# Two-stage attention with a gated residual and a top-two mixture of experts

A Trainium2 kernel in raw Bass, and a series of changes to it. Each change is traced through the code, then its result is given.

The kernel first projects pairs of 128-row tiles of `x` and the context to keys, queries and values, with float32 operands split into a high and a low f32r part and three matmuls per product. Two attention phases follow, then interpolation of the result, a gated residual, normalisation and a top-two router that scatters rows into expert slots in DRAM. A last loop runs over 8 experts, each with two weight matrices and a Gelu between them, in chunks of 128 hidden columns. PE makes all products in eight hand-assigned PSUM banks, the scalar engine writes most of the high parts and the activations, DVE most of the low parts and the routing arithmetic, and gpsimd the constants, some low parts and the indirect DMAs. Each engine has its own instruction stream, and named semaphores with explicit counts are what orders them.

## The inputs

The reference program's inputs, by name, type and shape:

~~~text
x: float32 [1, 2048, 256]
ctx_1024: float32 [1, 1601, 256]
g_xattn: float32 [1]
g_ffn: float32 [1]
L0_xattn_Wq_c: float32 [256, 256]
L0_xattn_bq_c: float32 [256]
L0_xattn_Wk_s: float32 [256, 256]
L0_xattn_bk_s: float32 [256]
L0_xattn_Wv_s: float32 [256, 256]
L0_xattn_bv_s: float32 [256]
L0_xattn_Wq_s: float32 [256, 256]
L0_xattn_bq_s: float32 [256]
L0_xattn_Wk_c: float32 [256, 256]
L0_xattn_bk_c: float32 [256]
L0_xattn_Wv_c: float32 [256, 256]
L0_xattn_bv_c: float32 [256]
L0_xattn_Wg: float32 [256, 512]
L0_xattn_bg: float32 [256]
L0_ffn_Wg: float32 [256, 8]
L0_ffn_W1: float32 [8, 256, 1024]
L0_ffn_b1: float32 [8, 1024]
L0_ffn_W2: float32 [8, 1024, 256]
L0_ffn_b2: float32 [8, 256]
~~~

## The kernel

This version passes the check below. Parts that the changes do not touch are left out, as marked.

~~~python
import concourse.bass as bass
from concourse import mybir
from contextlib import ExitStack, contextmanager
P = 128
D = 256
DC = D // P
E = 8
HID = 1024
HC = HID // P
CAP = 512
CT = CAP // P
L = 2048
LT = L // P
C = 1601
CTX = -(-C // P)
CREM = C - (CTX - 1) * P
XPAIRS, CPAIRS = LT // 2, -(-CTX // 2)
CKEYS = C + 1
BANK = 512
ROW = D + 3
SKIP = 1 << 20
SCALE = 1.0 / 16
STEP = L // P
LN_EPS = 1e-5
class Tile:
    def __init__(self, i, half, p):
        self.i, self.half, self.p = i, half, p
# ... lines 28 to 30 left out
    def back(self, d):
        p = (self.p - d) % 2
        return Tile(self.i - d, self.half - (d + p - self.p) // 2, p)
# ... lines 34 to 51 left out
def program(nc, x, ctx_in, g_xattn, g_ffn, Wq_c, bq_c, Wk_s, bk_s, Wv_s, bv_s, Wq_s, bq_s, Wk_c, bk_c,
# ... lines 53 to 55 left out
    ALU, ACT, AX = mybir.AluOpType, mybir.ActivationFunctionType, mybir.AxisListType
    stack = ExitStack()
    with stack:
# ... lines 59 to 64 left out
        def at(name, offset, shape, dt=f32):
            return nc.alloc_sbuf_tensor_at(name, shape, dt, offset=offset)
# ... lines 67 to 70 left out
        def sb(name, shape, dt=f32):
            return at(name, region(size(shape)), shape, dt)
# ... lines 73 to 79 left out
        def sem(name):
            return stack.enter_context(nc.semaphore(name))
# ... lines 82 to 99 left out
        tT = [[at(f"tT_{s}{p}", o + (2 * p + n) * 2 * D * 4, [P, DC, 2 * P], f32r) for n, s in enumerate(("high", "low"))] for p in range(2)]
        assert o + 8 * D * 4 <= r_work + 2 * L * 4 + 2 * LT * P * 4
        r_xres = region(2 * D * 4)
        tin = [sb("tin0", [P, 2, D]), at("tin1", r_xres, [P, 2, D])]
        x_all = at("x_all", r_vsub, [P, LT, D], f32)
        w_raw = at("w_raw", r_ksub, [P, 6, DC, D], f32)
        wg_raw = at("wg_raw", r_ksub + 6 * DC * D * 4, [P, DC, 2 * D], f32)
        wgT = sb("wgT", [P, 2 * DC, 2, D], f32r)
        ident = sb("ident", [P, P])
        before, every = sb("before", [P, P], f32r), sb("every", [P, P], f32r)
        upper = at("upper", r_vchar + 2048, [P, P])
        ones = at("ones_raw", r_vchar + 1024 + 512, [P, P])
        one = sb("one", [P, 1])
        tent = sb("tent", [P, P])
        tdist = sb("tdist", [P, P])
        tabs = sb("tabs", [P, P])
        tidx = at("tidx", r_vchar, [P, P], i32)
        VECS = E * HC + 4 * DC
        vec_rows = at("vec_rows", r_qsub + 1024, [VECS, P])
        vec_cols = sb("vec_cols", [P, VECS])
        b1c = vec_cols[:, 0:E * HC].rearrange("p (e c) -> p e c", c=HC)
        bias_cols = vec_cols[:, E * HC:VECS].rearrange("p (n c) -> p n c", c=DC)
# ... lines 122 to 165 left out
        lg = sb("lg", [P, E])
        lmax = sb("lmax", [P, 2])
        pe_ = sb("pe_", [P, E])
        psm = sb("psm", [P, 2])
        prob = sb("prob", [P, E])
        best = sb("best", [P, 8])
        besti = sb("besti", [P, 8], u32)
        bestf = sb("bestf", [P, 8])
        wsum = sb("wsum", [P, 2])
        oneh = sb("oneh", [P, 2, E], f32r)
        slot0 = sb("slot0", [P, E, CT])
        counts = sb("counts", [P, 2, E])
        rank = sb("rank", [P, 2, E])
        over = sb("over", [P, 2, E])
        slotf = sb("slotf", [P, 2])
        sloti = [sb(f"sloti{p}", [P, 2], u32) for p in range(2)]
        place = inside(r_kchar, r_ksub)
        w1_raw = [place(f"w1_raw{p}", [P, DC, HID]) for p in range(2)]
        w2_raw = [place(f"w2_raw{p}", [P, HC, D]) for p in range(2)]
# ... lines 185 to 202 left out
        sub_rows = nc.dram_tensor("sub_rows", [CTX * P + 1, D], f32, kind="Internal").ap()
        routed = nc.dram_tensor("routed", [2 * E * CAP, ROW], f32, kind="Internal").ap()
        bank = [stack.enter_context(nc.psum_tensor(f"bank{b}", [P, BANK], f32)) for b in range(8)]
        scores, ptb, obank, misc = bank[0:4], bank[4:6], bank[6], bank[7]
        names = {}
        def s(name):
            if name not in names:
                names[name] = sem(name)
            return names[name]
        def then_wait(eng, ins, name, count):
            ins.then_inc(s(name), 1)
            eng.wait_ge(s(name), count)
        RANK_STEPS, CHOICE_STEPS, NORM_STEPS = 5, 6, 2
# ... lines 216 to 219 left out
        XFIRST = 4
        UNITS = 8
        VEC_LOADS, CONSTS = 5, 6
        def unit_bank(u):
            return bank[(u + 4) % 8]
        def unit_in(u):
            return unit_bank(u)[:].rearrange("p (c o) -> p c o", c=DC)
        def unit_out(u, part):
            return wT[u][:, :, part] if u < 6 else wgT[:, (u - 6) * DC:(u - 5) * DC, part]
        T_BANK, K_BANK, Q_BANK, V_BANK = ((bank[4 + n], bank[n]) for n in range(4))
# ... lines 230 to 245 left out
        def wait_pair_of_two_before(eng, name, ph, u):
            if not (isinstance(u.i, int) and u.i < 2):
                eng.wait_ge(s(f"{ph}_{name}"), u.i - 1)
            elif ph == "c":
                eng.wait_ge(s(f"x_{name}"), XPAIRS - 1 + u.i)
        GROUPS_A = [range(4 * g, 4 * g + 4) for g in range(4)]
        GROUPS_B = [range(3 * g, 3 * g + 3) for g in range(3)] + [range(9, CTX)]
        CHUNKS_A = [(BANK * c, BANK) for c in range(4)]
        SLICE = CKEYS // 4 // 2 * 2
        CHUNKS_B = [(0, CKEYS - 3 * SLICE)] + [(CKEYS - (4 - c) * SLICE, SLICE) for c in (1, 2, 3)]
        AHEAD = HC - 2
        def ysum(c):
            return bank[c][:, 0:D]
# ... lines 259 to 261 left out
        def _(sp):
# ... lines 263 to 279 left out
            def load_context(u):
                wait_pair_of_two_before(sp, "T", "c", u)
                sp.dma_start(tin[u.p][:], ctx_in[0, bass.ds(u.i * 2 * P, 2 * P)].rearrange("(a p) d -> p a d", p=P)).then_inc(s(f"tin_in{u.p}"), 16)
# ... lines 283 to 302 left out
            def load_tile(t):
                wait(sp, s("base"), t.i - 1)
                sp.dma_start(xres[t.p][:], x[0, bass.ds(t.i * P, P)]).then_inc(s(f"xres_in{t.p}"), 16)
                wait(sp, s("interp"), t.i)
                sp.dma_start(subwin[:], sub_rows[bass.ds(t.i * (C // STEP), P)]).then_inc(s("subwin_in"), 16)
            load_tile(Tile(0, 0, 0))
            sp.wait_ge(s("a_pv"), CTX)
# ... lines 310 to 315 left out
            def load_bias(t):
                wait(sp, s("yb"), CT * (t.i - 1))
                sp.dma_start(b2r[:, t.p], b2[bass.ds(t.i, 1)].broadcast_to([P, D])).then_inc(s(f"b2_in{t.p}"), 16)
            def load_expert(t):
                sp.wait_ge(s("w1_split"), (t.i - 1) * HC)
                wait(sp, s("w2_split"), (t.i - 2) * HC)
                sp.dma_start(w1_raw[t.p][:], W1[bass.ds(t.i, 1)].rearrange("a (c p) h -> p (a c) h", p=P)).then_inc(s(f"w_in{t.p}"), 16)
                sp.dma_start(w2_raw[t.p][:], W2[bass.ds(t.i, 1)].rearrange("a (c p) d -> p (a c) d", p=P)).then_inc(s(f"w_in{t.p}"), 16)
                load_bias(t)
            sp.wait_ge(s("b_pv"), LT)
# ... lines 326 to 330 left out
            for p in range(2):
                sp.wait_ge(s(f"y_out{p}"), 16 * CT * E // 2)
        @block.gpsimd
        def _(gp):
            def apart(name, count):
                gp.wait_ge(s(name), count)
                gp.sem_inc(s("g_passed"), 1)
            gp.memset(ident[:], 0.0)
            gp.memset(zrow[:], 0.0)
            gp.memset(one[:], 1.0)
            gp.memset(ones[:], 1.0).then_inc(s("g_fill"), 1)
            gp.wait_ge(s("g_fill"), 1)
            gp.affine_select(out=ident[:], in_=ident[:], compare_op=ALU.not_equal, fill=1.0, base=0,
                             pattern=[[-1, P]], channel_multiplier=1)
            gp.affine_select(out=upper[:], in_=ones[:], compare_op=ALU.is_gt, fill=0.0, base=0,
                             pattern=[[1, P]], channel_multiplier=-1).then_inc(s("ident"), 1)
            gp.memset(mhalf[:], -0.5)
            gp.iota(ztok[:], pattern=[[1, CT]], base=L, channel_multiplier=CT)
            gp.iota(tidx[:], pattern=[[2 * C, P]], base=C + L, channel_multiplier=-2 * L)
            gp.iota(ie[:, 0:E], pattern=[[1, E]], base=0, channel_multiplier=0)
            gp.iota(ie[:, E:2 * E], pattern=[[CAP, E]], base=0, channel_multiplier=0)
            gp.iota(slot_i[:], pattern=[[CAP, E], [P, CT]], base=0, channel_multiplier=1)
            gp.iota(tok_i[:], pattern=[[0, 1]], base=0, channel_multiplier=1).then_inc(s("g_iota"), 1)
            gp.wait_ge(s("g_iota"), 1)
            gp.tensor_copy(zrow[:, :, ROW - 1], ztok[:]).then_inc(s("zrow"), 1)
            for v in (0, 1):
                gp.tensor_scalar(base_e[:, v], ie[:, E:2 * E], float(v * E * CAP), None, ALU.add)
                gp.tensor_scalar(full_e[:, v], ie[:, E:2 * E], float(v * E * CAP + CAP), None, ALU.add)
                gp.tensor_scalar(counts[:, v], ie[:, E:2 * E], float(v * E * CAP), None, ALU.add)
            gp.tensor_copy(iota_e[:], ie[:, 0:E])
            gp.tensor_copy(slot0[:], slot_i[:])
            gp.tensor_copy(every[:], ones[:])
            gp.wait_ge(s("ident"), 1)
            gp.tensor_copy(before[:], upper[:])
            gp.tensor_copy(token[:], tok_i[:])
            gp.tensor_scalar(tdist[:], tidx[:], 1.0 / (2 * L), None, ALU.mult).then_inc(s("g_consts"), 1)
            def deviations(u):
                gp.wait_ge(s("vpe"), u.i + 1)
                gp.tensor_tensor(rstd[:, u.p], vpe[:, u.p], mhalf[:, 0:2], ALU.pow).then_inc(s("rstd"), 1)
            tiles(gp, 0, XPAIRS, deviations)
            def split_queries(src, t, ph):
                q = src[:, bass.ds(t.i, 1)].rearrange("p a c l -> p (a c) l")
                if not (isinstance(t.i, int) and t.i < 2):
# ... lines 374 to 383 left out
            def residual_parts(j):
# ... lines 385 to 389 left out
                gp.wait_ge(s(f"xres_in{j.p}"), 16 * (j.half + 1))
                gp.tensor_tensor(base[:], subt[:], xres[j.p][:], ALU.add).then_inc(s("base"), 1)
            def inverse_deviation(j):
                gp.wait_ge(s("vpe1"), j.i + 1)
                gp.tensor_tensor(rs1[:, 1:2], rs1[:, 0:1], mhalf[:, 0:1], ALU.pow).then_inc(s("rs1"), 1)
            def route(j):
                apart("slots", j.i + 1)
                for v in range(2):
                    gp.indirect_dma_start(out=routed, out_offset=bass.IndirectOffsetOnAxis(ap=sloti[j.p][:, v:v + 1], axis=0),
                                          in_=row[j.p][:], in_offset=None,
                                          bounds_check=2 * E * CAP - 1, oob_is_err=False).then_inc(s(f"routed_out{j.p}"), 16)
            def b_step(t, cur=True, old=True, older=True, weights=False):
                if cur:
                    split_queries(qchar, t.ahead(1), "b")
                if old:
                    residual_parts(t.back(2))
                if weights:
                    split_first_weights(t.i - 4)
                if old:
                    inverse_deviation(t.back(2))
                if older:
                    route(t.back(3))
# ... lines 412 to 448 left out
            def expert(t, first=False, last=False):
                if not last:
                    gather(t.ahead(1))
                if not first:
                    w1_low(t, HC - 1)
                for hc in range(HC - 1):
                    if hc == 1 and not first:
                        add_rows(t.back(1))
                    if not last:
                        w1_low(t.ahead(1), hc)
# ... lines 459 to 469 left out
        @block.scalar
        def _(act):
            act.dma_start(x_all[:, 0:XFIRST], xv[:, 0:XFIRST]).then_inc(s("x_first"), 16)
            def weights_high(u):
                act.wait_ge(s("wt_T"), u + 1)
                act.activation(unit_out(u, 0), unit_in(u), ACT.Copy).then_inc(s("wt_high"), 1)
            for u in range(4):
                weights_high(u)
            act.wait_ge(s("g_consts"), 1)
            def proj_step(cur, old):
                if cur:
                    ph, u, n = cur
                    act.wait_ge(s(f"{ph}_T"), u.i + 1)
                    act.activation(tT[u.p][0][:, :, 0:n * P], T_BANK[u.p][:].rearrange("p (c l) -> p c l", c=DC)[:, :, 0:n * P],
                                   ACT.Copy).then_inc(s(f"{ph}_tT_high"), 1)
                    if not old:
                        for u in range(4, UNITS):
                            weights_high(u)
                if old:
                    ph, j, n = old
                    kd, vd, qd, bn = (kchar, vchar, qchar, 0) if ph == "x" else (ksub, vsub, qsub, 2)
                    if ph == "x" and isinstance(j.i, int) and j.i == 0:
                        act.wait_ge(s("vec_T"), 1)
                        act.activation(vec_cols[:], V_BANK[1][:, 0:VECS], ACT.Copy).then_inc(s("vec_cols"), 1)
                        act.wait_ge(s("vec_cols"), 1)
                    act.wait_ge(s(f"{ph}_mm"), j.i + 1)
                    if ph == "c" and isinstance(j.i, int) and j.i == 0:
                        act.wait_ge(s("empty_in"), 16 * 2 * E)
                    for oc in range(DC):
                        cols = slice(oc * 2 * P, oc * 2 * P + n * P)
                        m = act.activation(kd[0][:, oc, bass.ds(j.i * 2 * P, n * P)], K_BANK[j.p][:, cols], ACT.Identity,
                                           bias=bias_cols[:, bn + 1, oc:oc + 1])
                    m.then_inc(s(f"{ph}_high_k"), 1)
                    for oc in range(DC):
                        cols = slice(oc * 2 * P, oc * 2 * P + n * P)
                        act.activation(qd[:, bass.ds(j.i * 2, n), oc], Q_BANK[j.p][:, cols].rearrange("p (a l) -> p a l", a=n), ACT.Identity,
                                       bias=bias_cols[:, bn, oc:oc + 1])
                    act.activation(vd[:, bass.ds(j.i * 2, n), 0:D], V_BANK[j.p][:, 0:n * D].rearrange("p (a d) -> p a d", a=n),
                                   ACT.Copy).then_inc(s(f"{ph}_high_kqv"), 1)
            pairs(act, proj_step)
            act.wait_ge(s("consts_in"), CONSTS * 16)
            act.activation(tgains[:], gains[:], ACT.Tanh).then_inc(s("tgains"), 1)
            def high(t, g, ph, groups):
                n = len(groups[g])
                act.wait_ge(s(f"{ph}_T{g % 2}"), 2 * t.i + g // 2 + 1)
                act.activation(pt[0][:, groups[g][0]:groups[g][0] + n], ptb[g % 2][:, 0:n * P].rearrange("p (k l) -> p k l", k=n),
                               ACT.Copy).then_inc(s(f"{ph}_high{g % 2}"), 1)
            def exps(t, c, ph, chunks, keys):
                act.wait_ge(s(f"{ph}_bias"), t.i + 1)
                o, w = chunks[c][0], min(chunks[c][1], keys - chunks[c][0])
                act.activation(probs[t.p][:, o:o + w], scores[c][:, 0:w], ACT.Exp, bias=nbias[:, t.p:t.p + 1], scale=SCALE,
                               accum_out=esum[:, t.p, c:c + 1]).then_inc(s(f"{ph}_exp"), 1)
            def a_step(t, cur=True, prev=True):
                b = t.back(1)
                for g in range(2):
# ... lines 525 to 535 left out
            tiles(act, 1, CTX, a_step)
            def tent_weights(j):
                if isinstance(j.i, int) and j.i == 0:
                    act.wait_ge(s("g_consts"), 1)
                else:
                    act.wait_ge(s("interp"), j.i)
                    act.wait_ge(s("tdist"), j.i)
                act.activation(tabs[:], tdist[:], ACT.Abs).then_inc(s("tabs"), 1)
                act.wait_ge(s("tabs"), j.i + 1)
                act.activation(tent[:], tabs[:], ACT.Relu, scale=-1.0, bias=one[:]).then_inc(s("tent"), 1)
            def rows_transposed(o):
                act.wait_ge(s("xn2_T"), o.i + 1)
                act.activation(xn2T[:], obank[:, 0:D].rearrange("p (c l) -> p c l", c=DC), ACT.Copy).then_inc(s("xn2T"), 1)
            def interpolated(j):
                act.wait_ge(s("interp"), j.i + 1)
                if not (isinstance(j.i, int) and j.i < 1):
                    act.wait_ge(s("base"), j.i)
                act.activation(sub[:], misc[:, 0:D], ACT.Copy)
                act.activation(subt[:], misc[:, 0:D], ACT.Copy, scale=tgains[:, 0:1]).then_inc(s("sub"), 1)
            def logit_exps(o):
                act.wait_ge(s("lmax"), o.i + 1)
                act.activation(pe_[:], obank[:, 0:E], ACT.Exp, bias=lmax[:, 0:1], accum_out=psm[:, 0:1]).then_inc(s("lexp"), 1)
            def gate_high(j):
                act.wait_ge(s("gate_T"), j.i + 1)
                act.activation(ginT[0][:], misc[:].rearrange("p (c l) -> p c l", c=2 * DC), ACT.Copy).then_inc(s("gin_high"), 1)
            def gate_tanh(j):
                act.wait_ge(s("z"), j.i + 1)
                act.activation(tgate[:], zgate[:], ACT.Tanh, scale=0.5).then_inc(s("tgate"), 1)
            def b_step(t, cur=True, prev=True, old=True, older=True):
                b, j, o = t.back(1), t.back(2), t.back(3)
                if old:
                    interpolated(j)
                if older:
                    rows_transposed(o)
                if old:
                    gate_high(j)
                if older:
                    logit_exps(o)
                if prev:
                    high(b, 0, "b", GROUPS_B)
                    high(b, 1, "b", GROUPS_B)
                    high(b, 2, "b", GROUPS_B)
                if cur:
                    exps(t, 0, "b", CHUNKS_B, C)
                if old:
                    gate_tanh(j)
                if prev:
                    high(b, 3, "b", GROUPS_B)
                if cur:
                    exps(t, 1, "b", CHUNKS_B, C)
                    exps(t, 2, "b", CHUNKS_B, C)
                    exps(t, 3, "b", CHUNKS_B, C)
                if old:
                    act.wait_ge(s("x1"), j.i + 1)
                    act.dma_start(ov[bass.ds(j.i * P, P)], x1[j.p][:]).then_inc(s(f"x1_out{j.p}"), 16)
                if prev:
                    tent_weights(b)
# ... lines 593 to 604 left out
            def rows_high(t):
                for dc in range(DC):
                    act.wait_ge(s("xg_T"), DC * t.i + dc + 1)
                    act.activation(xgT[t.p][0][:, dc], bank[4 + dc][:], ACT.Copy).then_inc(s("xgT_high"), 1)
            def weighted(t, c):
                act.wait_ge(s("yb"), CT * t.i + c + 1)
                if c == 0 and not (isinstance(t.i, int) and t.i == 0):
                    b = t.back(1)
                    act.wait_ge(s(f"y_out{b.p}"), 16 * CT * (b.half + 1))
                act.activation(yo[:, c], yb[:, c], ACT.Copy, scale=wt[:, t.p, c:c + 1]).then_inc(s("yo"), 1)
            def gelu(t, hc):
                act.wait_ge(s("h_mm"), HC * t.i + hc + 1)
                if not (isinstance(t.i, int) and t.i == 0 and hc < 2):
                    act.wait_ge(s("hid_low"), HC * t.i + hc - 1)
                act.activation(hid[hc % 2][:], bank[6 + hc % 2][:], ACT.Gelu_apprx_tanh,
                               bias=b1c[:, bass.ds(t.i, 1), hc].rearrange("p a -> p a")).then_inc(s("gelu"), 1)
            def w1_high(t, hc):
                if hc == 0:
                    act.wait_ge(s(f"w_in{t.p}"), 32 * (t.half + 1))
                cols = slice(hc * P, hc * P + P)
                act.wait_ge(s("h_mm"), HC * (t.i - 1) + hc + 1)
                act.activation(w1s[0][:, :, cols], w1_raw[t.p][:, :, cols], ACT.Copy).then_inc(s("w1_high"), 1)
            def w2_high(t, hc):
                act.wait_ge(s("y_mm"), CT * (HC * (t.i - 1) + hc + 1))
                act.activation(w2s[:, hc, 0], w2_raw[t.p][:, hc], ACT.Copy).then_inc(s("w2_high"), 1)
            def chunk_before(t, hc, lag, first, last, body):
                if hc >= lag and not last:
                    body(t.ahead(1), hc - lag)
                elif hc < lag and not first:
                    body(t, hc - lag + HC)
            def expert(t, first=False, last=False):
                for hc in range(HC):
                    gelu(t, hc)
# ... lines 638 to 654 left out
        def _(dve):
# ... lines 656 to 679 left out
            def proj_step(cur, old):
                if cur:
                    ph, u, n = cur
                    if ph == "x" and not (isinstance(u.i, int) and u.i in (0, XPAIRS - 1)):
                        norm(u.ahead(1))
                    dve.wait_ge(s(f"{ph}_tT_high"), u.i + 1)
                    dve.tensor_tensor(tT[u.p][1][:, :, 0:n * P], T_BANK[u.p][:].rearrange("p (c l) -> p c l", c=DC)[:, :, 0:n * P],
                                      tT[u.p][0][:, :, 0:n * P].bitcast(f32), ALU.subtract).then_inc(s(f"{ph}_tT_low"), 1)
                    if not old:
                        for w in range(4, UNITS):
                            weights_low(w)
                    if ph == "x" and isinstance(u.i, int) and u.i == 0:
                        dve.wait_ge(s("x_rest"), 16)
                    if ph == "x" and not (isinstance(u.i, int) and u.i >= XPAIRS - 2):
                        x_moments(u.ahead(2))
                if old:
                    ph, j, n = old
                    kd, vd, bn = (kchar, vchar, 0) if ph == "x" else (ksub, vsub, 2)
                    if ph == "x" and isinstance(j.i, int) and j.i == 0:
                        dve.wait_ge(s("vec_cols"), 1)
                    dve.wait_ge(s(f"{ph}_high_k"), j.i + 1)
                    for oc in range(DC):
                        at_ = bass.ds(j.i * 2 * P, n * P)
                        dve.scalar_tensor_tensor(kd[1][:, oc, at_], K_BANK[j.p][:, oc * 2 * P:oc * 2 * P + n * P], bias_cols[:, bn + 1, oc:oc + 1],
                                                 kd[0][:, oc, at_].bitcast(f32), ALU.add, ALU.subtract)
                    dve.wait_ge(s(f"{ph}_high_kqv"), j.i + 1)
                    dve.tensor_tensor(vd[:, bass.ds(j.i * 2, n), D:2 * D], V_BANK[j.p][:, 0:n * D].rearrange("p (a d) -> p a d", a=n),
                                      vd[:, bass.ds(j.i * 2, n), 0:D].bitcast(f32), ALU.subtract).then_inc(s(f"{ph}_low_v"), 1)
# ... lines 708 to 781 left out
            def rank_rows(j):
                dve.wait_ge(s("rank_mm"), j.i + 1)
                wait(dve, s("counts"), j.i)
                dve.tensor_tensor(rank[:], misc[:, 0:2 * E].rearrange("p (v e) -> p v e", v=2), counts[:], ALU.add).then_inc(s("rank_chain"), 1)
                dve.tensor_tensor(counts[:], misc[:, 2 * E:4 * E].rearrange("p (v e) -> p v e", v=2), counts[:], ALU.add).then_inc(s("counts"), 1)
            def slots(j):
                dve.wait_ge(s("rank_chain"), RANK_STEPS * j.i + 1)
                then_wait(dve, dve.tensor_tensor(over[:], rank[:], full_e[:], ALU.is_ge), "rank_chain", RANK_STEPS * j.i + 2)
                then_wait(dve, dve.scalar_tensor_tensor(rank[:], over[:], float(SKIP), rank[:], ALU.mult, ALU.add), "rank_chain", RANK_STEPS * j.i + 3)
                then_wait(dve, dve.tensor_tensor(rank[:], rank[:], oneh[:].bitcast(f32), ALU.mult), "rank_chain", RANK_STEPS * j.i + 4)
                then_wait(dve, dve.reduce_sum(slotf[:], rank[:], AX.X), "rank_chain", RANK_STEPS * j.i + 5)
                dve.tensor_copy(sloti[j.p][:], slotf[:]).then_inc(s("slots"), 1)
            def gate_low(j):
                dve.wait_ge(s("gin_high"), j.i + 1)
                dve.tensor_tensor(ginT[1][:], misc[:].rearrange("p (c l) -> p c l", c=2 * DC), ginT[0][:].bitcast(f32), ALU.subtract).then_inc(s("gin_low"), 1)
            def gate_argument(j):
                dve.wait_ge(s("gate_mm"), j.i + 1)
                dve.tensor_tensor(zgate[:], misc[:, 0:D], bias_rows[:, 2], ALU.add).then_inc(s("z"), 1)
            def mix(j):
                dve.wait_ge(s("tgate"), j.i + 1)
                dve.wait_ge(s("diff"), j.i + 1)
                then_wait(dve, dve.scalar_tensor_tensor(mixed[:], tgate[:], 1.0, diff[:], ALU.add, ALU.mult), "mixed", j.i + 1)
                dve.wait_ge(s("base"), j.i + 1)
                if not (isinstance(j.i, int) and j.i < 2):
                    dve.wait_ge(s(f"x1_out{j.p}"), 16 * j.half)
                dve.scalar_tensor_tensor(x1[j.p][:], mixed[:], thalf[:], base[:], ALU.mult, ALU.add).then_inc(s("x1"), 1)
            def moments(j):
                dve.wait_ge(s("x1"), j.i + 1)
                then_wait(dve, dve.bn_stats(st1[:], x1[j.p][:]), "st1", j.i + 1)
                dve.sem_inc(s("v_passed"), 1)
                then_wait(dve, dve.bn_aggr(mv1[:], st1[:]), "mv1", j.i + 1)
                dve.tensor_scalar(rs1[:, 0:1], mv1[:, 1:2], LN_EPS, None, ALU.add).then_inc(s("vpe1"), 1)
            def norm_rows(j):
                dve.wait_ge(s("rs1"), j.i + 1)
                if not (isinstance(j.i, int) and j.i < 2):
                    dve.wait_ge(s(f"routed_out{j.p}"), 32 * j.half)
                dve.tensor_scalar(row[j.p][:, 0:D], x1[j.p][:], mv1[:, 0:1], rs1[:, 1:2], ALU.subtract, ALU.mult).then_inc(s("xn2"), 1)
            def logit_maxima(o):
                dve.wait_ge(s("logits"), o.i + 1)
                dve.tensor_reduce(lmax[:, 0:1], obank[:, 0:E], AX.X, ALU.max, negate=True).then_inc(s("lmax"), 1)
            def choose(o):
                n = CHOICE_STEPS * o.i
                dve.wait_ge(s("lexp"), o.i + 1)
                then_wait(dve, dve.reciprocal(psm[:, 1:2], psm[:, 0:1]), "choice_chain", n + 1)
                then_wait(dve, dve.tensor_scalar(prob[:], pe_[:], psm[:, 1:2], None, ALU.mult), "choice_chain", n + 2)
                dve.sem_inc(s("v_passed"), 1)
                then_wait(dve, dve.max(best[:], prob[:]), "choice_chain", n + 3)
                dve.sem_inc(s("v_passed"), 1)
                dve.max_index(besti[:], best[:], prob[:]).then_inc(s("besti"), 1)
# ... lines 831 to 844 left out
            def b_step(t, cur=True, prev=True, old=True, older=True):
                b, j, o = t.back(1), t.back(2), t.back(3)
                if cur:
                    maxima(t, 0, "b", CHUNKS_B, C)
                if old:
                    dve.wait_ge(s("tabs"), j.i + 1)
                    dve.tensor_scalar(tdist[:], tdist[:], C / STEP - C // STEP, None, ALU.add).then_inc(s("tdist"), 1)
                if cur:
                    maxima(t, 1, "b", CHUNKS_B, C)
                if old:
                    gate_low(j)
                if cur:
                    maxima(t, 2, "b", CHUNKS_B, C)
                if older:
                    logit_maxima(o)
                if prev:
                    low(b, 0, "b", GROUPS_B)
                if older:
                    choose(o)
                if cur:
                    maxima(t, 3, "b", CHUNKS_B, C)
                    row_maxima(t, "b")
                if prev:
                    low(b, 1, "b", GROUPS_B)
                if cur:
                    softmax_bias(t, "b")
                if old:
                    gate_argument(j)
                if prev:
                    low(b, 2, "b", GROUPS_B)
                if older:
                    choice_weights(o)
                if prev:
                    low(b, 3, "b", GROUPS_B)
                if old:
                    mix(j)
                if prev:
                    inverse_sums(b, "b")
                if old:
                    moments(j)
                if older:
                    rank_rows(o)
                if prev and not cur:
                    attention_rows(b, "b", 0)
                if old:
                    norm_rows(j)
                if prev and cur:
                    attention_rows(b, "b", 0)
                if older:
                    slots(o)
            dve.wait_ge(s("g_consts"), 1)
            dve.wait_ge(s("tgains"), 1)
            dve.tensor_scalar(thalf[:], tgains[:, 0:1], 0.5, None, ALU.mult).then_inc(s("thalf"), 1)
            dve.wait_ge(s("sub_edge"), 48)
            dve.wait_ge(s("sub_out1"), 16 * ((CTX - 1) // 2))
# ... lines 900 to 908 left out
            by_chunk = lambda v: v.rearrange("p (e a) -> p e a", a=1).broadcast_to([P, E, CT])
            then_wait(dve, dve.tensor_tensor(first_free[:], counts[:, 0], full_e[:, 0], ALU.min), "e_chain", 1)
            dve.tensor_tensor(second[:], slot0[:], by_chunk(first_free[:]), ALU.is_ge)
            then_wait(dve, dve.scalar_tensor_tensor(shift[:], base_e[:, 0], float(E * CAP), first_free[:], ALU.add, ALU.subtract), "e_chain", 2)
            then_wait(dve, dve.tensor_tensor(slot[:], second[:], by_chunk(shift[:]), ALU.mult), "e_chain", 3)
            then_wait(dve, dve.tensor_tensor(slot[:], slot[:], slot0[:], ALU.add), "e_chain", 4)
            def places(t):
                if not (isinstance(t.i, int) and t.i < 2):
                    dve.wait_ge(s(f"xg_in{t.p}"), 16 * CT * t.half)
                dve.tensor_copy(gcur[t.p][:], slot[:, bass.ds(t.i, 1)].rearrange("p a c -> p (a c)")).then_inc(s("gcur"), 1)
            def rows_low(t):
                for dc in range(DC):
                    dve.wait_ge(s("xgT_high"), DC * t.i + dc + 1)
                    dve.tensor_tensor(xgT[t.p][1][:, dc], bank[4 + dc][:], xgT[t.p][0][:, dc].bitcast(f32), ALU.subtract).then_inc(s("xgT_low"), 1)
            def weights_and_tokens(t):
                dve.wait_ge(s(f"xg_in{t.p}"), 16 * CT * (t.half + 1))
                m = second[:, bass.ds(t.i, 1)].rearrange("p a c -> p (a c)")
                then_wait(dve, dve.tensor_tensor(wd[:], xg[t.p][:, :, D + 1], xg[t.p][:, :, D], ALU.subtract), "wd", 2 * t.i + 1)
                then_wait(dve, dve.tensor_tensor(wd[:], wd[:], m, ALU.mult), "wd", 2 * t.i + 2)
                dve.tensor_tensor(wt[:, t.p], wd[:], xg[t.p][:, :, D], ALU.add)
                if not (isinstance(t.i, int) and t.i < 2):
                    dve.wait_ge(s(f"y_out{t.p}"), 16 * CT * t.half)
                dve.tensor_copy(tok[t.p][:], xg[t.p][:, :, D + 2]).then_inc(s("wt"), 1)
            def output_rows(t, c):
                dve.wait_ge(s("y_mm"), CT * (HC * t.i + HC - 1) + c + 1)
                if c == 0:
                    dve.wait_ge(s(f"b2_in{t.p}"), 16 * (t.half + 1))
                    if not (isinstance(t.i, int) and t.i == 0):
                        dve.wait_ge(s("yo"), CT * t.i)
                dve.tensor_tensor(yb[:, c], ysum(c), b2r[:, t.p], ALU.add).then_inc(s("yb"), 1)
            def split_hidden(t, hc):
                dve.wait_ge(s("gelu"), HC * t.i + hc + 1)
                if not (isinstance(t.i, int) and t.i == 0 and hc < 2):
                    dve.wait_ge(s("y_mm"), CT * (HC * t.i + hc - 1))
                dve.tensor_copy(hs[hc % 2][0][:], hid[hc % 2][:]).then_inc(s("hid_high"), 1)
                dve.wait_ge(s("hid_high"), HC * t.i + hc + 1)
                dve.tensor_tensor(hs[hc % 2][1][:], hid[hc % 2][:], hs[hc % 2][0][:].bitcast(f32), ALU.subtract).then_inc(s("hid_low"), 1)
            def w2_low(t, hc):
                dve.wait_ge(s("w2_high"), HC * (t.i - 1) + hc + 1)
                dve.tensor_tensor(w2s[:, hc, 1], w2_raw[t.p][:, hc], w2s[:, hc, 0].bitcast(f32), ALU.subtract).then_inc(s("w2_split"), 1)
            def expert(t, first=False, last=False):
                if not last:
                    places(t.ahead(1))
# ... lines 952 to 975 left out
        def _(pe):
            def three(dst, lhs, rhs, start, stop):
                pe.matmul(dst, lhs[0], rhs[0], start=start, stop=False)
                pe.matmul(dst, lhs[0], rhs[1], start=False, stop=False)
                return pe.matmul(dst, lhs[1], rhs[0], start=False, stop=stop)
            pe.wait_ge(s("ident"), 1)
            def weight_transposes(u):
                pe.wait_ge(s(f"weight_in{min(u, 6)}"), 16)
# ... lines 984 to 990 left out
            def proj_step(cur, old):
                if cur:
                    ph, u, n = cur
                    if ph == "x" and isinstance(u.i, int) and u.i < 2:
                        pe.wait_ge(s("wt_low"), 4 * u.i + 1)
                    if ph == "x":
                        pe.wait_ge(s("tin_norm"), u.i + 1)
                    else:
                        pe.wait_ge(s(f"tin_in{u.p}"), 16 * (u.half + 1))
                    wait_pair_of_two_before(pe, "tT_low", ph, u)
                    for dc in range(DC):
                        for a in range(n):
                            m = pe.transpose(T_BANK[u.p][:, (dc * 2 + a) * P:(dc * 2 + a + 1) * P], tin[u.p][:, a, dc * P:(dc + 1) * P], ident[:])
                    m.then_inc(s(f"{ph}_T"), 1)
                    if not old:
                        for u in range(4, UNITS):
                            weight_transposes(u)
                if old:
                    ph, j, n = old
                    w0 = 0 if ph == "x" else 3
                    pe.wait_ge(s(f"{ph}_tT_low"), j.i + 1)
                    wait_pair_of_two_before(pe, "low_v", ph, j)
                    if ph == "x" and isinstance(j.i, int) and j.i == 0:
                        pe.wait_ge(s("wt_low"), 4)
                    if ph == "x" and j.p == 1:
                        pe.wait_ge(s("vec_cols"), 1)
                    for dst, w in ((K_BANK, wT[w0 + 1]), (Q_BANK, wT[w0])):
                        for oc in range(DC):
                            for dc in range(DC):
                                three(dst[j.p][:, oc * 2 * P:oc * 2 * P + n * P],
                                      [w[:, dc, h, oc * P:(oc + 1) * P] for h in range(2)],
                                      [tT[j.p][h][:, dc, 0:n * P] for h in range(2)], dc == 0, dc == DC - 1)
                    for a in range(n):
                        for dc in range(DC):
                            m = three(V_BANK[j.p][:, a * D:(a + 1) * D], [tT[j.p][h][:, dc, a * P:(a + 1) * P] for h in range(2)],
                                      [wT[w0 + 2][:, dc, h] for h in range(2)], dc == 0, dc == DC - 1)
                    m.then_inc(s(f"{ph}_mm"), 1)
                    if ph == "x" and isinstance(j.i, int) and j.i == 0:
                        pe.wait_ge(s("wt_low"), UNITS)
                        pe.wait_ge(s("vecs_in"), VEC_LOADS * 16)
                        pe.transpose(V_BANK[1][:, 0:VECS], vec_rows[:], ident[0:VECS, 0:VECS]).then_inc(s("vec_T"), 1)
            pairs(pe, proj_step)
            def score(t, c, ph, k, chunks):
# ... lines 1034 to 1115 left out
            def interpolate(j):
                pe.wait_ge(s("tent"), j.i + 1)
                pe.wait_ge(s("subwin_in"), 16 * (j.i + 1))
                if not (isinstance(j.i, int) and j.i < 2):
                    pe.wait_ge(s("counts"), j.i - 1)
                elif isinstance(j.i, int) and j.i == 1:
                    pe.wait_ge(s("z"), 1)
                pe.matmul(misc[:, 0:D], tent[:], subwin[:], start=True, stop=True).then_inc(s("interp"), 1)
            def gate_transposes(j):
                pe.wait_ge(s("b_att"), j.i + 1)
# ... lines 1126 to 1134 left out
                    m = three(misc[:, 0:D], [ginT[h][:, k] for h in range(2)], [wgT[:, k, h] for h in range(2)], k == 0, k == 2 * DC - 1)
                m.then_inc(s("gate_mm"), 1)
            def rank_products(o):
                pe.wait_ge(s("oneh"), 2 * (o.i + 1))
                if isinstance(o.i, int) and o.i == LT - 1:
                    pe.wait_ge(s("counts"), LT - 1)
                else:
                    pe.wait_ge(s("z"), o.i + 2)
                pe.matmul(misc[:, 0:2 * E], before[:], oneh[:].rearrange("p v e -> p (v e)"), start=True, stop=True)
                pe.matmul(misc[:, 2 * E:4 * E], every[:], oneh[:].rearrange("p v e -> p (v e)"), start=True, stop=True).then_inc(s("rank_mm"), 1)
            def b_step(t, cur=True, prev=True, old=True, older=True):
                b, j, o = t.back(1), t.back(2), t.back(3)
                if cur:
                    score(t, 0, "b", ksub, CHUNKS_B)
                if old:
                    interpolate(j)
                if cur:
                    score(t, 1, "b", ksub, CHUNKS_B)
                if older:
                    norm_transposes(o)
                if old:
                    gate_transposes(j)
                if cur:
                    score(t, 2, "b", ksub, CHUNKS_B)
                if older:
                    logit_products(o)
                if prev:
                    transpose_probs(b, 0, "b", GROUPS_B)
                if cur:
                    score(t, 3, "b", ksub, CHUNKS_B)
                if old:
                    gate_products(j)
                if prev:
                    transpose_probs(b, 1, "b", GROUPS_B)
                    transpose_probs(b, 2, "b", GROUPS_B)
                    if older:
                        pe.wait_ge(s("lexp"), o.i + 1)
                    values(b, 0, "b", vsub, GROUPS_B)
                    transpose_probs(b, 3, "b", GROUPS_B)
                    values(b, 1, "b", vsub, GROUPS_B)
                    values(b, 2, "b", vsub, GROUPS_B)
                if older:
                    rank_products(o)
                if prev:
                    values(b, 3, "b", vsub, GROUPS_B)
# ... lines 1180 to 1203 left out
            def outputs(t, hc):
                if isinstance(t.i, int) and t.i == 0:
                    pe.wait_ge(s("w2_first"), hc + 1)
                else:
                    pe.wait_ge(s("w2_split"), HC * (t.i - 1) + hc + 1)
                pe.wait_ge(s("hid_low"), HC * t.i + hc + 1)
                for c in range(CT):
                    if hc == 0 and not (isinstance(t.i, int) and t.i == 0):
                        pe.wait_ge(s("yb"), CT * (t.i - 1) + c + 1)
                    h = hs[hc % 2]
                    m = three(ysum(c), [h[n][:, c * P:(c + 1) * P] for n in range(2)],
                              [w2s[:, hc, n] for n in range(2)], hc == 0, hc == HC - 1)
                    m.then_inc(s("y_mm"), 1)
            def expert(t, first=False, last=False):
                for hc in range(HC):
                    hidden(t, hc)
                    if hc == AHEAD and not last:
                        transpose_rows(t.ahead(1))
                    if hc > 0:
                        outputs(t, hc - 1)
                    elif not first:
                        outputs(t.back(1), HC - 1)
# ... lines 1226 to 1234 left out
_INS = ['x', 'ctx_1024', 'g_xattn', 'g_ffn', 'L0_xattn_Wq_c', 'L0_xattn_bq_c', 'L0_xattn_Wk_s', 'L0_xattn_bk_s',
# ... lines 1236 to 1238 left out
def kernel(**inputs):
# ... lines 1240 to 1245 left out
    for name in _INS:
        a = _np.ascontiguousarray(inputs[name])
        arrays[f"in_{name}_dram"] = a
        args.append(nc.dram_tensor(f"in_{name}_dram", a.shape, _mybir.dt.from_np(a.dtype), kind="ExternalInput").ap())
    out = nc.dram_tensor("out_0_dram", (1, L, D), _mybir.dt.float32, kind="ExternalOutput").ap()
# ... lines 1251 to 1254 left out
~~~

## The check

Each version is built for the chip and then run in the instruction-level simulator with its race detector on. The run must end, and the outputs must be finite and agree with the reference within bounds. A version can fail by a data race (a PSUM bank conflict among them), a semaphore race, a deadlock, NaN or inf, wrong values, a read of memory that it has not written, or a refusal by the build. The simulator fills memory that was never written with NaN and refuses most reads of bytes that still belong to an earlier tile.

## Change 1, to the kernel above

This one passes the check and is taken as given; some later changes start from it.

~~~diff
--- before.py
+++ after.py
@@ -625,7 +625,7 @@
                 act.wait_ge(s("h_mm"), HC * (t.i - 1) + hc + 1)
                 act.activation(w1s[0][:, :, cols], w1_raw[t.p][:, :, cols], ACT.Copy).then_inc(s("w1_high"), 1)
             def w2_high(t, hc):
-                act.wait_ge(s("y_mm"), CT * (HC * (t.i - 1) + hc + 1))
+                act.wait_ge(s("y_mm"), HC * (t.i - 1) + hc + 1)
                 act.activation(w2s[:, hc, 0], w2_raw[t.p][:, hc], ACT.Copy).then_inc(s("w2_high"), 1)
             def chunk_before(t, hc, lag, first, last, body):
                 if hc >= lag and not last:
@@ -788,7 +788,7 @@
                 dve.wait_ge(s("rank_chain"), RANK_STEPS * j.i + 1)
                 then_wait(dve, dve.tensor_tensor(over[:], rank[:], full_e[:], ALU.is_ge), "rank_chain", RANK_STEPS * j.i + 2)
                 then_wait(dve, dve.scalar_tensor_tensor(rank[:], over[:], float(SKIP), rank[:], ALU.mult, ALU.add), "rank_chain", RANK_STEPS * j.i + 3)
-                then_wait(dve, dve.tensor_tensor(rank[:], rank[:], oneh[:].bitcast(f32), ALU.mult), "rank_chain", RANK_STEPS * j.i + 4)
+                then_wait(dve, dve.tensor_tensor(rank[:], rank[:], oneh[:], ALU.mult), "rank_chain", RANK_STEPS * j.i + 4)
                 then_wait(dve, dve.reduce_sum(slotf[:], rank[:], AX.X), "rank_chain", RANK_STEPS * j.i + 5)
                 dve.tensor_copy(sloti[j.p][:], slotf[:]).then_inc(s("slots"), 1)
             def gate_low(j):
~~~

## Change 2, on top of change 1

~~~diff
--- before.py
+++ after.py
@@ -106,10 +106,8 @@
         wg_raw = at("wg_raw", r_ksub + 6 * DC * D * 4, [P, DC, 2 * D], f32)
         wgT = sb("wgT", [P, 2 * DC, 2, D], f32r)
         ident = sb("ident", [P, P])
-        before, every = sb("before", [P, P], f32r), sb("every", [P, P], f32r)
-        upper = at("upper", r_vchar + 2048, [P, P])
-        ones = at("ones_raw", r_vchar + 1024 + 512, [P, P])
-        one = sb("one", [P, 1])
+        before = sb("before", [P, P])
+        ones = sb("ones", [P, P])
         tent = sb("tent", [P, P])
         tdist = sb("tdist", [P, P])
         tabs = sb("tabs", [P, P])
@@ -172,7 +170,7 @@
         besti = sb("besti", [P, 8], u32)
         bestf = sb("bestf", [P, 8])
         wsum = sb("wsum", [P, 2])
-        oneh = sb("oneh", [P, 2, E], f32r)
+        oneh = sb("oneh", [P, 2, E])
         slot0 = sb("slot0", [P, E, CT])
         counts = sb("counts", [P, 2, E])
         rank = sb("rank", [P, 2, E])
@@ -337,12 +335,11 @@
                 gp.sem_inc(s("g_passed"), 1)
             gp.memset(ident[:], 0.0)
             gp.memset(zrow[:], 0.0)
-            gp.memset(one[:], 1.0)
             gp.memset(ones[:], 1.0).then_inc(s("g_fill"), 1)
             gp.wait_ge(s("g_fill"), 1)
             gp.affine_select(out=ident[:], in_=ident[:], compare_op=ALU.not_equal, fill=1.0, base=0,
                              pattern=[[-1, P]], channel_multiplier=1)
-            gp.affine_select(out=upper[:], in_=ones[:], compare_op=ALU.is_gt, fill=0.0, base=0,
+            gp.affine_select(out=before[:], in_=ones[:], compare_op=ALU.is_gt, fill=0.0, base=0,
                              pattern=[[1, P]], channel_multiplier=-1).then_inc(s("ident"), 1)
             gp.memset(mhalf[:], -0.5)
             gp.iota(ztok[:], pattern=[[1, CT]], base=L, channel_multiplier=CT)
@@ -359,9 +356,6 @@
                 gp.tensor_scalar(counts[:, v], ie[:, E:2 * E], float(v * E * CAP), None, ALU.add)
             gp.tensor_copy(iota_e[:], ie[:, 0:E])
             gp.tensor_copy(slot0[:], slot_i[:])
-            gp.tensor_copy(every[:], ones[:])
-            gp.wait_ge(s("ident"), 1)
-            gp.tensor_copy(before[:], upper[:])
             gp.tensor_copy(token[:], tok_i[:])
             gp.tensor_scalar(tdist[:], tidx[:], 1.0 / (2 * L), None, ALU.mult).then_inc(s("g_consts"), 1)
             def deviations(u):
@@ -488,10 +482,6 @@
                 if old:
                     ph, j, n = old
                     kd, vd, qd, bn = (kchar, vchar, qchar, 0) if ph == "x" else (ksub, vsub, qsub, 2)
-                    if ph == "x" and isinstance(j.i, int) and j.i == 0:
-                        act.wait_ge(s("vec_T"), 1)
-                        act.activation(vec_cols[:], V_BANK[1][:, 0:VECS], ACT.Copy).then_inc(s("vec_cols"), 1)
-                        act.wait_ge(s("vec_cols"), 1)
                     act.wait_ge(s(f"{ph}_mm"), j.i + 1)
                     if ph == "c" and isinstance(j.i, int) and j.i == 0:
                         act.wait_ge(s("empty_in"), 16 * 2 * E)
@@ -542,7 +532,7 @@
                     act.wait_ge(s("tdist"), j.i)
                 act.activation(tabs[:], tdist[:], ACT.Abs).then_inc(s("tabs"), 1)
                 act.wait_ge(s("tabs"), j.i + 1)
-                act.activation(tent[:], tabs[:], ACT.Relu, scale=-1.0, bias=one[:]).then_inc(s("tent"), 1)
+                act.activation(tent[:], tabs[:], ACT.Relu, scale=-1.0, bias=ones[:, 0:1]).then_inc(s("tent"), 1)
             def rows_transposed(o):
                 act.wait_ge(s("xn2_T"), o.i + 1)
                 act.activation(xn2T[:], obank[:, 0:D].rearrange("p (c l) -> p c l", c=DC), ACT.Copy).then_inc(s("xn2T"), 1)
@@ -625,7 +615,7 @@
                 act.wait_ge(s("h_mm"), HC * (t.i - 1) + hc + 1)
                 act.activation(w1s[0][:, :, cols], w1_raw[t.p][:, :, cols], ACT.Copy).then_inc(s("w1_high"), 1)
             def w2_high(t, hc):
-                act.wait_ge(s("y_mm"), HC * (t.i - 1) + hc + 1)
+                act.wait_ge(s("y_mm"), CT * (HC * (t.i - 1) + hc + 1))
                 act.activation(w2s[:, hc, 0], w2_raw[t.p][:, hc], ACT.Copy).then_inc(s("w2_high"), 1)
             def chunk_before(t, hc, lag, first, last, body):
                 if hc >= lag and not last:
@@ -1141,7 +1131,7 @@
                 else:
                     pe.wait_ge(s("z"), o.i + 2)
                 pe.matmul(misc[:, 0:2 * E], before[:], oneh[:].rearrange("p v e -> p (v e)"), start=True, stop=True)
-                pe.matmul(misc[:, 2 * E:4 * E], every[:], oneh[:].rearrange("p v e -> p (v e)"), start=True, stop=True).then_inc(s("rank_mm"), 1)
+                pe.matmul(misc[:, 2 * E:4 * E], ones[:], oneh[:].rearrange("p v e -> p (v e)"), start=True, stop=True).then_inc(s("rank_mm"), 1)
             def b_step(t, cur=True, prev=True, old=True, older=True):
                 b, j, o = t.back(1), t.back(2), t.back(3)
                 if cur:
~~~

The change makes before, ones and oneh plain f32 buffers, drops every, upper and one, restores CT in w2_high, and removes the vec_cols copy from the scalar engine's proj_step. Two things are to be checked: whether before and ones are complete and unchanged whenever rank_products and tent_weights read them, and whether vec_cols is written and its semaphore raised before the waits in proj_step need it.

`gp.memset(ones[:], 1.0)` raises `g_fill`, and gpsimd waits for 1 before the `affine_select` that reads `ones`, writes `before` and raises `ident`. PE opens with `pe.wait_ge(s("ident"), 1)`, and `tent_weights` follows a wait on `g_consts`, raised after that `g_fill` wait. Both buffers now come from `sb`, and no printed line writes them again. The masks are complete and intact.

The deleted activation was the printed writer of `vec_cols` and carried its increment. For `x` pair 0 the scalar engine now goes straight to `x_mm` >= 1. PE raises that count after pair 0's products, before it transposes `vec_rows`, and with `j.p` 0 it waits for no `vec_cols`. The activation from `K_BANK[0]` then takes `bias_cols[:, 1, 0:1]`, column 66 of `vec_cols`, which nothing has written.

DVE's wait for `vec_cols` 1 and PE's wait on odd pairs can never be met either. The scalar engine's read depends on neither, so it happens before those engines could leave the machine stuck.

Verdict: it reads memory that it has not written, or goes out of bounds.

Result: the version read memory that it had not written, or went out of bounds.

~~~text
RuntimeError: Attempt to read data for sbuf tensor vec_cols_85 (id: 42) accessed memory that's uninitialized
~~~

## Change 3, on top of change 1

~~~diff
--- before.py
+++ after.py
@@ -106,10 +106,8 @@
         wg_raw = at("wg_raw", r_ksub + 6 * DC * D * 4, [P, DC, 2 * D], f32)
         wgT = sb("wgT", [P, 2 * DC, 2, D], f32r)
         ident = sb("ident", [P, P])
-        before, every = sb("before", [P, P], f32r), sb("every", [P, P], f32r)
-        upper = at("upper", r_vchar + 2048, [P, P])
-        ones = at("ones_raw", r_vchar + 1024 + 512, [P, P])
-        one = sb("one", [P, 1])
+        before = sb("before", [P, P])
+        ones = sb("ones", [P, P])
         tent = sb("tent", [P, P])
         tdist = sb("tdist", [P, P])
         tabs = sb("tabs", [P, P])
@@ -172,7 +170,7 @@
         besti = sb("besti", [P, 8], u32)
         bestf = sb("bestf", [P, 8])
         wsum = sb("wsum", [P, 2])
-        oneh = sb("oneh", [P, 2, E], f32r)
+        oneh = sb("oneh", [P, 2, E])
         slot0 = sb("slot0", [P, E, CT])
         counts = sb("counts", [P, 2, E])
         rank = sb("rank", [P, 2, E])
@@ -337,12 +335,11 @@
                 gp.sem_inc(s("g_passed"), 1)
             gp.memset(ident[:], 0.0)
             gp.memset(zrow[:], 0.0)
-            gp.memset(one[:], 1.0)
             gp.memset(ones[:], 1.0).then_inc(s("g_fill"), 1)
             gp.wait_ge(s("g_fill"), 1)
             gp.affine_select(out=ident[:], in_=ident[:], compare_op=ALU.not_equal, fill=1.0, base=0,
                              pattern=[[-1, P]], channel_multiplier=1)
-            gp.affine_select(out=upper[:], in_=ones[:], compare_op=ALU.is_gt, fill=0.0, base=0,
+            gp.affine_select(out=before[:], in_=ones[:], compare_op=ALU.is_gt, fill=0.0, base=0,
                              pattern=[[1, P]], channel_multiplier=-1).then_inc(s("ident"), 1)
             gp.memset(mhalf[:], -0.5)
             gp.iota(ztok[:], pattern=[[1, CT]], base=L, channel_multiplier=CT)
@@ -359,9 +356,6 @@
                 gp.tensor_scalar(counts[:, v], ie[:, E:2 * E], float(v * E * CAP), None, ALU.add)
             gp.tensor_copy(iota_e[:], ie[:, 0:E])
             gp.tensor_copy(slot0[:], slot_i[:])
-            gp.tensor_copy(every[:], ones[:])
-            gp.wait_ge(s("ident"), 1)
-            gp.tensor_copy(before[:], upper[:])
             gp.tensor_copy(token[:], tok_i[:])
             gp.tensor_scalar(tdist[:], tidx[:], 1.0 / (2 * L), None, ALU.mult).then_inc(s("g_consts"), 1)
             def deviations(u):
@@ -542,7 +536,7 @@
                     act.wait_ge(s("tdist"), j.i)
                 act.activation(tabs[:], tdist[:], ACT.Abs).then_inc(s("tabs"), 1)
                 act.wait_ge(s("tabs"), j.i + 1)
-                act.activation(tent[:], tabs[:], ACT.Relu, scale=-1.0, bias=one[:]).then_inc(s("tent"), 1)
+                act.activation(tent[:], tabs[:], ACT.Relu, scale=-1.0, bias=ones[:, 0:1]).then_inc(s("tent"), 1)
             def rows_transposed(o):
                 act.wait_ge(s("xn2_T"), o.i + 1)
                 act.activation(xn2T[:], obank[:, 0:D].rearrange("p (c l) -> p c l", c=DC), ACT.Copy).then_inc(s("xn2T"), 1)
@@ -1141,7 +1135,7 @@
                 else:
                     pe.wait_ge(s("z"), o.i + 2)
                 pe.matmul(misc[:, 0:2 * E], before[:], oneh[:].rearrange("p v e -> p (v e)"), start=True, stop=True)
-                pe.matmul(misc[:, 2 * E:4 * E], every[:], oneh[:].rearrange("p v e -> p (v e)"), start=True, stop=True).then_inc(s("rank_mm"), 1)
+                pe.matmul(misc[:, 2 * E:4 * E], ones[:], oneh[:].rearrange("p v e -> p (v e)"), start=True, stop=True).then_inc(s("rank_mm"), 1)
             def b_step(t, cur=True, prev=True, old=True, older=True):
                 b, j, o = t.back(1), t.back(2), t.back(3)
                 if cur:
~~~

The change makes before, ones and oneh plain f32 buffers, drops every, upper and one, and points rank_products and the tent_weights bias at the remaining buffers. Two things are to be checked: whether before and ones are complete and unchanged whenever rank_products and tent_weights read them, and whether the dtypes of before, ones and oneh suit every instruction that writes or reads them.

`gp.memset(ones[:], 1.0)` raises `g_fill`, and `gp.wait_ge(s("g_fill"), 1)` stands before the `affine_select` that reads `ones`, writes `before` and raises `ident`. PE starts with `pe.wait_ge(s("ident"), 1)`, so `rank_products` finds both complete. For `tent_weights` the scalar engine waits on `g_consts`, which gpsimd raises after passing `g_fill`. The deleted wait on `ident` served only the copy from `upper`, which is gone too.

`ones` no longer lies in `r_vchar`, where the value rows are written: both buffers are `sb` allocations of 512 bytes per partition, and no printed line writes either again. They hold the same ones and the same strict triangle as the copies they replace.

Both matmuls pair f32 with f32: `before` with `oneh`, then `ones` with `oneh`. The memset and the select write f32, which the PE reads as such. In `slots` the product of `rank` and `oneh[:]` is f32 throughout, with no view needed. `ones[:, 0:1]` has the `[P, 1]` f32 shape that `one[:]` had. Each printed writer and reader is suited.

Verdict: it passes the check.

Result: the version passed the check.

## Change 4, on top of change 3

~~~diff
--- before.py
+++ after.py
@@ -471,6 +471,10 @@
                 weights_high(u)
             act.wait_ge(s("g_consts"), 1)
             def proj_step(cur, old):
+                if old and old[0] == "x" and isinstance(old[1].i, int) and old[1].i == 0:
+                    act.wait_ge(s("vec_T"), 1)
+                    act.activation(vec_cols[:], V_BANK[1][:, 0:VECS], ACT.Copy).then_inc(s("vec_cols"), 1)
+                    act.wait_ge(s("vec_cols"), 1)
                 if cur:
                     ph, u, n = cur
                     act.wait_ge(s(f"{ph}_T"), u.i + 1)
@@ -482,10 +486,6 @@
                 if old:
                     ph, j, n = old
                     kd, vd, qd, bn = (kchar, vchar, qchar, 0) if ph == "x" else (ksub, vsub, qsub, 2)
-                    if ph == "x" and isinstance(j.i, int) and j.i == 0:
-                        act.wait_ge(s("vec_T"), 1)
-                        act.activation(vec_cols[:], V_BANK[1][:, 0:VECS], ACT.Copy).then_inc(s("vec_cols"), 1)
-                        act.wait_ge(s("vec_cols"), 1)
                     act.wait_ge(s(f"{ph}_mm"), j.i + 1)
                     if ph == "c" and isinstance(j.i, int) and j.i == 0:
                         act.wait_ge(s("empty_in"), 16 * 2 * E)
@@ -924,8 +924,8 @@
                     dve.wait_ge(s(f"y_out{t.p}"), 16 * CT * t.half)
                 dve.tensor_copy(tok[t.p][:], xg[t.p][:, :, D + 2]).then_inc(s("wt"), 1)
             def output_rows(t, c):
-                dve.wait_ge(s("y_mm"), CT * (HC * t.i + HC - 1) + c + 1)
                 if c == 0:
+                    dve.wait_ge(s("y_mm"), HC * (t.i + 1))
                     dve.wait_ge(s(f"b2_in{t.p}"), 16 * (t.half + 1))
                     if not (isinstance(t.i, int) and t.i == 0):
                         dve.wait_ge(s("yo"), CT * t.i)
@@ -933,7 +933,7 @@
             def split_hidden(t, hc):
                 dve.wait_ge(s("gelu"), HC * t.i + hc + 1)
                 if not (isinstance(t.i, int) and t.i == 0 and hc < 2):
-                    dve.wait_ge(s("y_mm"), CT * (HC * t.i + hc - 1))
+                    dve.wait_ge(s("y_mm"), HC * t.i + hc - 1)
                 dve.tensor_copy(hs[hc % 2][0][:], hid[hc % 2][:]).then_inc(s("hid_high"), 1)
                 dve.wait_ge(s("hid_high"), HC * t.i + hc + 1)
                 dve.tensor_tensor(hs[hc % 2][1][:], hid[hc % 2][:], hs[hc % 2][0][:].bitcast(f32), ALU.subtract).then_inc(s("hid_low"), 1)
@@ -1006,7 +1006,7 @@
                     wait_pair_of_two_before(pe, "low_v", ph, j)
                     if ph == "x" and isinstance(j.i, int) and j.i == 0:
                         pe.wait_ge(s("wt_low"), 4)
-                    if ph == "x" and j.p == 1:
+                    if ph == "x" and isinstance(j.i, int) and j.i == 1:
                         pe.wait_ge(s("vec_cols"), 1)
                     for dst, w in ((K_BANK, wT[w0 + 1]), (Q_BANK, wT[w0])):
                         for oc in range(DC):
@@ -1207,7 +1207,7 @@
                     h = hs[hc % 2]
                     m = three(ysum(c), [h[n][:, c * P:(c + 1) * P] for n in range(2)],
                               [w2s[:, hc, n] for n in range(2)], hc == 0, hc == HC - 1)
-                    m.then_inc(s("y_mm"), 1)
+                m.then_inc(s("y_mm"), 1)
             def expert(t, first=False, last=False):
                 for hc in range(HC):
                     hidden(t, hc)
~~~

The change moves the vec_cols copy to the top of the scalar proj_step, narrows the tensor engine's vec_cols wait, and raises y_mm once per outputs call with two waits rescaled. Two things are to be checked: whether every y_mm wait, w2_high's included, matches one increment per outputs call, and whether vec_T can be raised before act issues the x_tT_high that follows its new wait.

`m.then_inc(s("y_mm"), 1)` now stands after the loop over `c`, on the last of the call's matmuls. The Trainium skill's page "TensorE: Matmul & The Clock Gate" says matmuls complete in program order, so that count covers all four `c`. `w2_high` awaits `HC * (t.i - 1) + hc + 1`, the calls through the previous expert's chunk `hc`. `split_hidden` awaits `HC * t.i + hc - 1`, through chunk `hc - 2`, the last reader of `hs[hc % 2]`. `output_rows` awaits `HC * (t.i + 1)` at `c` 0; later `c` follow on DVE. The last chunk's call has no `yb` wait, so its count arrives.

For `vec_T` PE passes `x_T` 2, which `x_tT_high` 2 needs anyway, then awaits `x_tT_low` 1, `wt_low` 8 and `vecs_in` 80. The first two stem from the step without `old`. No printed line ties any of the three to `x_tT_high` 2, so the moved wait ends.

Pair 1's write of `V_BANK[1]` needs `x_tT_low` 2, hence `x_tT_high` 2, which the scalar engine issues after its `vec_cols` wait. That orders the bank even where the narrowed test skips PE's wait.

Verdict: it passes the check.

Result: the version passed the check.
